# Shared walk helper for the projection phase's unit loop, and a selectable peel depth for the attention phase's batch loop

A Trainium2 kernel in raw Bass, reviewed for correctness before it was run.

## The reference

~~~python
import numpy as np
import jax
import jax.numpy as jnp
def _softmax(x, axis=-1):
    return jax.nn.softmax(x, axis=axis)
def _gelu(x):
    return jax.nn.gelu(x, approximate=True)
def _silu(x):
    return jax.nn.silu(x)
def _sigmoid(x):
    return jax.nn.sigmoid(x)
def _layernorm(x, axis=-1, eps=1e-05):
    m = jnp.mean(x, axis=axis, keepdims=True)
    v = jnp.var(x, axis=axis, keepdims=True)
    return (x - m) / jnp.sqrt(v + eps)
def _scatter_add(tgt, idx, src, axis=0):
    return tgt.at[idx].add(src)
def _segment_sum(src, seg, n):
    return jax.ops.segment_sum(src, seg, n)
kernel_name = 'mk_xattn_ffn_d1_seqx_r4_064692'
def setup_inputs(seed: int=0):
    np.random.seed(seed)
    _w = jnp.asarray
    def _rec_inputs():
        import jax
        import jax.numpy as jnp
        _rk = jax.random.key(seed)
        x = -0.0003929 + 0.9999 * jax.random.normal(jax.random.fold_in(_rk, 1), (16, 256, 256), jnp.float32)
        _lenS = 256 - jax.random.randint(jax.random.fold_in(_rk, 7), (16,), 0, max(1, 256 // 4) + 1, jnp.int32)
        _lenS2 = 256 - jax.random.randint(jax.random.fold_in(_rk, 8), (16,), 0, max(1, 256 // 4) + 1, jnp.int32)
        _ctx_768P = jax.random.normal(jax.random.fold_in(_rk, 11), (16, 16, 192), jnp.float32)
        _ctx_768c = jax.random.dirichlet(jax.random.fold_in(_rk, 511), 0.3 * jnp.ones((16,), jnp.float32), (16, 256))
        _ctx_768t = jnp.einsum('bsk,bkd->bsd', _ctx_768c, _ctx_768P)
        _ctx_768t = _ctx_768t * jax.lax.rsqrt(jnp.mean(jnp.square(_ctx_768t)) + 1e-12) * 0.953939
        ctx_768 = 2.09791e-05 + 1.00001 * (_ctx_768t + 0.3 * jax.random.normal(jax.random.fold_in(_rk, 611), (16, 256, 192), jnp.float32))
        return (x, ctx_768)
    x, ctx_768 = _rec_inputs()
    def _L0_xattn_setup():
        import jax, jax.numpy as jnp
        import numpy as np
        EMBED_DIM = 256
        HIDDEN_DIM = 256
        NUM_HEADS = 16
        CONTEXT_DIM = 192
        HEAD_DIM = EMBED_DIM // NUM_HEADS
        SCALE = HEAD_DIM ** (-0.5)
        def _split_heads(x):
            b, n, _ = x.shape
            return x.reshape(b, n, NUM_HEADS, -1).transpose(0, 2, 1, 3)
        key = jax.random.key(seed)
        ks = jax.random.split(key, 7)
        B, N, M = (4, 1024, 256)
        tokens = jax.random.normal(ks[0], (B, N, HIDDEN_DIM), dtype=jnp.float32)
        context = jax.random.normal(ks[1], (B, M, CONTEXT_DIM), dtype=jnp.float32)
        Wq = jax.random.normal(ks[2], (HIDDEN_DIM, EMBED_DIM), dtype=jnp.float32) * HIDDEN_DIM ** (-0.5)
        Wk = jax.random.normal(ks[3], (CONTEXT_DIM, EMBED_DIM), dtype=jnp.float32) * CONTEXT_DIM ** (-0.5)
        Wv = jax.random.normal(ks[4], (CONTEXT_DIM, HIDDEN_DIM), dtype=jnp.float32) * CONTEXT_DIM ** (-0.5)
        Wo = jax.random.normal(ks[5], (HIDDEN_DIM, HIDDEN_DIM), dtype=jnp.float32) * HIDDEN_DIM ** (-0.5)
        bo = jax.random.normal(ks[6], (HIDDEN_DIM,), dtype=jnp.float32) * 0.01
        return {'tokens': tokens, 'context': context, 'Wq': Wq, 'Wk': Wk, 'Wv': Wv, 'Wo': Wo, 'bo': bo}
    _L0_xattn_all = _L0_xattn_setup()
    _L0_xattn_in = {k: v for k, v in _L0_xattn_all.items() if k in ('Wq', 'Wk', 'Wv', 'Wo', 'bo')}
    del _L0_xattn_all
    def _L0_ffn_setup():
        import jax, jax.numpy as jnp
        import numpy as np
        DIM = 256
        HIDDEN = 768
        SCALE = 1.0 / 127.0
        def _dequant(w_int, dtype):
            return w_int.astype(dtype) * jnp.asarray(SCALE, dtype)
        key = jax.random.key(seed)
        k_x, k_g, k_u, k_d = jax.random.split(key, 4)
        x = jax.random.normal(k_x, (4, 512, DIM), dtype=jnp.float32)
        w_gate = jax.random.randint(k_g, (HIDDEN, DIM), -127, 128, dtype=jnp.int32)
        w_up = jax.random.randint(k_u, (HIDDEN, DIM), -127, 128, dtype=jnp.int32)
        w_down = jax.random.randint(k_d, (DIM, HIDDEN), -127, 128, dtype=jnp.int32)
        return {'x': x, 'w_gate': w_gate, 'w_up': w_up, 'w_down': w_down}
    _L0_ffn_all = _L0_ffn_setup()
    _L0_ffn_in = {k: v for k, v in _L0_ffn_all.items() if k in ('w_gate', 'w_up', 'w_down')}
    del _L0_ffn_all
    return {'x': x, 'ctx_768': ctx_768, 'L0_xattn_Wq': _L0_xattn_in['Wq'], 'L0_xattn_Wk': _L0_xattn_in['Wk'], 'L0_xattn_Wv': _L0_xattn_in['Wv'], 'L0_xattn_Wo': _L0_xattn_in['Wo'], 'L0_xattn_bo': _L0_xattn_in['bo'], 'L0_ffn_w_gate': _L0_ffn_in['w_gate'], 'L0_ffn_w_up': _L0_ffn_in['w_up'], 'L0_ffn_w_down': _L0_ffn_in['w_down']}
def reference(x, ctx_768, L0_xattn_Wq, L0_xattn_Wk, L0_xattn_Wv, L0_xattn_Wo, L0_xattn_bo, L0_ffn_w_gate, L0_ffn_w_up, L0_ffn_w_down):
    import jax
    import jax.numpy as jnp
    def _L0_xattn_ref(tokens, context, Wq, Wk, Wv, Wo, bo):
        import jax, jax.numpy as jnp
        import numpy as np
        EMBED_DIM = 256
        HIDDEN_DIM = 256
        NUM_HEADS = 16
        CONTEXT_DIM = 192
        HEAD_DIM = EMBED_DIM // NUM_HEADS
        SCALE = HEAD_DIM ** (-0.5)
        def _split_heads(x):
            b, n, _ = x.shape
            return x.reshape(b, n, NUM_HEADS, -1).transpose(0, 2, 1, 3)
        Q = _split_heads(tokens @ Wq)
        K = _split_heads(context @ Wk)
        V = _split_heads(context @ Wv)
        scores = jnp.einsum('bhnd,bhmd->bhnm', Q, K) * SCALE
        attn = jax.nn.softmax(scores, axis=-1)
        out = jnp.einsum('bhnm,bhmd->bhnd', attn, V)
        b, h, n, d = out.shape
        out = out.transpose(0, 2, 1, 3).reshape(b, n, h * d)
        return out @ Wo + bo
    def _L0_ffn_ref(x, w_gate, w_up, w_down):
        import jax, jax.numpy as jnp
        import numpy as np
        DIM = 256
        HIDDEN = 768
        SCALE = 1.0 / 127.0
        def _dequant(w_int, dtype):
            return w_int.astype(dtype) * jnp.asarray(SCALE, dtype)
        wg = _dequant(w_gate, x.dtype)
        wu = _dequant(w_up, x.dtype)
        wd = _dequant(w_down, x.dtype)
        gate = jnp.einsum('bsd,hd->bsh', x, wg)
        up = jnp.einsum('bsd,hd->bsh', x, wu)
        h = jax.nn.silu(gate) * up
        return jnp.einsum('bsh,dh->bsd', h, wd)
    x = x + _L0_xattn_ref(_layernorm(x, axis=-1), ctx_768, L0_xattn_Wq, L0_xattn_Wk, L0_xattn_Wv, L0_xattn_Wo, L0_xattn_bo)
    x = x + _L0_ffn_ref(_layernorm(x, axis=-1), L0_ffn_w_gate, L0_ffn_w_up, L0_ffn_w_down)
    return x
_drawn_inputs = setup_inputs
def setup_inputs(seed=0):
    import zlib
    import numpy as np
    out = dict(_drawn_inputs(seed))
    spreads = {}
    factors = {'L0_xattn_bo': 4.235}
    for name, (base, spread) in spreads.items():
        noise = np.random.default_rng([zlib.crc32(name.encode()), seed]).standard_normal(out[name].shape)
        drawn = base * np.exp(spread * noise) if base else spread * noise
        out[name] = jnp.asarray(drawn.astype(out[name].dtype))
    for name, factor in factors.items():
        out[name] = (out[name] * factor).astype(out[name].dtype)
    return out
~~~

## The kernel before

This version passed the check below.

Parts that the change does not touch are left out, as marked.

~~~python
import concourse.bass as bass
from concourse import mybir
from contextlib import ExitStack
F32 = mybir.dt.float32
F16 = mybir.dt.float16
I32 = mybir.dt.int32
ALU = mybir.AluOpType
ACT = mybir.ActivationFunctionType
AXX = mybir.AxisListType.X
B, N, D = 16, 256, 256
C = 192
H, HD = 16, 16
FF = 768
P = 128
PAIRS = H // 2
GROUPS = H // 4
U = 512
NU = B * N // U
UT = U // P
TILES = B * N // P
DK = D // P
FT = FF // P
EPS = 1e-5
WS = 16.0
SC = float(HD) ** -0.5
HS = 1.0 / 16.0
W_SCALE = 1.0 / 127.0
INT_EXACT = 2048.0
ROW_ZERO, ROW_MAX = 3 * HD, 3 * HD + 1
RING = 4
def early(u):
    return isinstance(u, int) and u < 2
def block_program(nc, x, ctx_t, wq, wk, wv, wo, bo, wg, wu, wd, out):
    stack = ExitStack()
    with stack:
        def sb(name, shape, dt, where=stack):
            return where.enter_context(nc.sbuf_tensor(name, shape, dt))
        def sem(name, where=stack):
            return where.enter_context(nc.semaphore(name))
# ... lines 40 to 46 left out
        q_dram = nc.dram_tensor("q_split", (B, 2, 2, P, N), F16, kind="Internal").ap()
        k_dram = nc.dram_tensor("k_split", (B, 2, 2, P, N), F16, kind="Internal").ap()
# ... lines 49 to 63 left out
def project(nc, x, ctx_t, wq, wk, wv, wo, bo, x1, ident, half, eps, bo_bc, wo_h, wo_l, q_dram, k_dram,
            v_all, q_stack, k_stack, v_pad):
    stack = ExitStack()
    with stack:
        def sb(name, shape, dt):
            return stack.enter_context(nc.sbuf_tensor(name, shape, dt))
        def sem(name):
            return stack.enter_context(nc.semaphore(name))
# ... lines 72 to 90 left out
        ps_x = stack.enter_context(nc.psum_tensor("ps_x", [P, DK, U], F32))
        ps_q = stack.enter_context(nc.psum_tensor("ps_q", [P, 2, U], F32))
        ps_k = stack.enter_context(nc.psum_tensor("ps_k", [P, 2, U], F32))
        ps_v = stack.enter_context(nc.psum_tensor("ps_v", [P, 2, U], F32))
# ... lines 95 to 101 left out
        w_hi, w_lo = sem("w_hi"), sem("w_lo")
        stats_done, mv_done, var_done, rstd_done, xn_done = (sem(n) for n in (
            "stats_done", "mv_done", "var_done", "rstd_done", "xn_done"))
        ctx_split = sem("ctx_split")
        ones_made, k_zeroed, ones_loaded = sem("ones_made"), sem("k_zeroed"), sem("ones_loaded")
        xt_ready, xt_hi, xt_lo = sem("xt_ready"), sem("xt_hi"), sem("xt_lo")
        q_ready, q_hi, q_lo = sem("q_ready"), sem("q_hi"), sem("q_lo")
        k_ready, k_hi, k_lo = sem("k_ready"), sem("k_hi"), sem("k_lo")
        v_ready, v_copied = sem("v_ready"), sem("v_copied")
        block = stack.enter_context(nc.Block())
        @block.sync
        def _(sp):
            def load_unit(u, s, turn):
                if turn is not None:
                    sp.wait_ge(x_loaded[s], 16 * turn)
                sp.dma_start(x1[:, bass.ds(UT * u, UT), :],
                             x[bass.ds(U * u, U), :].rearrange("(t p) d -> p t d", p=P)).then_inc(x_loaded[s], 16)
            def load_ctx(u, s):
                src = ctx_t[bass.ds(2 * u, 2), :, :].rearrange("b c t -> c b t")
                sp.dma_start(ctx_raw[s][:, 0, :].rearrange("c (b t) -> c b t", b=2),
                             src[0:P]).then_inc(ctx_loaded[s], 16)
                sp.dma_start(ctx_raw[s][0:C - P, 1, :].rearrange("c (b t) -> c b t", b=2),
                             src[P:C]).then_inc(ctx_loaded[s], 16)
            def store_unit(u, s):
                sp.wait_ge(k_hi, u + 1)
                sp.dma_start(k_dram[bass.ds(2 * u, 2), :, 0].rearrange("b e p t -> p (b e) t"),
                             k_h[s][:].rearrange("p b e t -> p (b e) t")).then_inc(k_stored[s], 16)
                sp.wait_ge(k_lo, 2 * u + 2)
                sp.dma_start(k_dram[bass.ds(2 * u, 2), :, 1].rearrange("b e p t -> p (b e) t"),
                             k_l[s][:].rearrange("p b e t -> p (b e) t")).then_inc(k_stored[s], 16)
                sp.wait_ge(q_hi, u + 1)
                sp.dma_start(q_dram[bass.ds(2 * u, 2), :, 0].rearrange("b e p t -> p (b e) t"),
                             q_h[s][:].rearrange("p b e t -> p (b e) t")).then_inc(q_stored[s], 16)
                sp.wait_ge(q_lo, 2 * u + 2)
                sp.dma_start(q_dram[bass.ds(2 * u, 2), :, 1].rearrange("b e p t -> p (b e) t"),
                             q_l[s][:].rearrange("p b e t -> p (b e) t")).then_inc(q_stored[s], 16)
            load_unit(0, 0, None)
            load_ctx(0, 0)
            for raw, src in ((w_raw[2], wk), (w_raw[3], wv)):
                sp.dma_start(raw[:, 0, :], src[0:P, :]).then_inc(w_loaded, 16)
                sp.dma_start(raw[0:C - P, 1, :], src[P:C, :]).then_inc(w_loaded, 16)
            sp.dma_start(w_raw[0][:], wq.rearrange("(k p) n -> p k n", p=P)).then_inc(w_loaded, 16)
            load_unit(1, 1, None)
            load_ctx(1, 1)
            sp.dma_start(w_raw[1][:], wo.rearrange("(k p) n -> p k n", p=P)).then_inc(w_loaded, 16)
            sp.dma_start(bo_bc[:], bo.partition_broadcast(P)).then_inc(bo_loaded, 16)
            sp.wait_ge(ones_made, 1)
            for r in range(RING):
                sp.wait_ge(k_zeroed, r + 1)
                sp.dma_start(k_stack[r][ROW_MAX:ROW_MAX + 65:64],
                             ones[:].unsqueeze(1).to_broadcast([2, PAIRS, N])).then_inc(ones_loaded, 16)
            with sp.Fori(0, NU // 2 - 1) as j:
                for s in range(2):
                    load_unit(2 * j + s + 2, s, j + 1)
                    sp.wait_ge(ctx_split, 4 * (2 * j + s) + 4)
                    load_ctx(2 * j + s + 2, s)
                    store_unit(2 * j + s, s)
            store_unit(NU - 2, 0)
            store_unit(NU - 1, 1)
            sp.wait_ge(bo_loaded, 16)
            sp.wait_ge(ones_loaded, 16 * RING)
            for s in range(2):
                sp.wait_ge(q_stored[s], 32 * NU // 2)
                sp.wait_ge(k_stored[s], 32 * NU // 2)
        @block.gpsimd
        def _(pool):
            nc.gpsimd.memset(ident[:], 0.0).then_inc(ident_zero, 1)
            pool.wait_ge(ident_zero, 1)
            nc.gpsimd.affine_select(out=ident[:], in_=ident[:], compare_op=ALU.not_equal, fill=1.0, base=0,
                                    pattern=[[-1, P]], channel_multiplier=1).then_inc(consts_ready, 1)
            nc.gpsimd.memset(half[:], -0.5).then_inc(consts_ready, 1)
            nc.gpsimd.memset(eps[:], EPS).then_inc(consts_ready, 1)
            pool.wait_ge(consts_ready, 3)
            for r in range(RING):
                nc.gpsimd.memset(v_pad[r][:, :, :, HD:HD + 1], 1.0)
                nc.gpsimd.memset(v_pad[r][:, :, :, HD + 1:32], 0.0)
            def rstd_unit(u, s):
                pool.wait_ge(mv_done, u + 1)
                if not (isinstance(u, int) and u == 0):
                    pool.wait_ge(rstd_done, u)
                nc.gpsimd.tensor_tensor(var_eps[:], mean_var[s][:, :, 1], eps[:], ALU.add).then_inc(var_done, 1)
                pool.wait_ge(var_done, u + 1)
                nc.gpsimd.tensor_tensor(rstd[s][:], var_eps[:], half[:], ALU.pow).then_inc(rstd_done, 1)
            def split_ctx(u, s):
                for k, rows in ((0, P), (1, C - P)):
                    nc.gpsimd.tensor_copy(ctx_h[s][0:rows, k, :], ctx_raw[s][0:rows, k, :]).then_inc(ctx_split, 1)
                    pool.wait_ge(ctx_split, 4 * u + 2 * k + 1)
                    nc.gpsimd.tensor_tensor(ctx_l[s][0:rows, k, :], ctx_raw[s][0:rows, k, :],
                                            ctx_h[s][0:rows, k, :], ALU.subtract).then_inc(ctx_split, 1)
            pool.wait_ge(ctx_loaded[0], 32)
            split_ctx(0, 0)
            rstd_unit(0, 0)
            rstd_unit(1, 1)
            pool.wait_ge(ctx_loaded[1], 32)
            split_ctx(1, 1)
            for r in range(RING):
                nc.gpsimd.memset(q_stack[r][:].rearrange("p a t -> p (a t)").bitcast(I32), 0)
            with pool.Fori(0, NU // 2 - 1) as j:
                for s in range(2):
                    pool.wait_ge(ctx_loaded[s], 32 * (j + 2))
                    pool.wait_ge(v_ready, 2 * j + s + 1)
                    rstd_unit(2 * j + s + 2, s)
                    split_ctx(2 * j + s + 2, s)
        @block.vector
        def _(dve):
            def stats_unit(u, s, turn):
                dve.wait_ge(x_loaded[s], 16 * (turn + 1))
                if not early(u):
                    dve.wait_ge(mv_done, u - 1)
                    dve.wait_ge(xn_done, u - 1)
                    dve.wait_ge(rstd_done, u - 1)
                for t in range(UT):
                    last = nc.vector.bn_stats(stats[s][:, t, :], x1[:, bass.ds(UT * u + t, 1), :].rearrange("p a d -> p (a d)"))
                last.then_inc(stats_done, 1)
            def aggregate_unit(u, s):
                for t in range(UT):
                    last = nc.vector.bn_aggr(mean_var[s][:, t, :], stats[s][:, t, :])
                last.then_inc(mv_done, 1)
            def normalise_unit(u, s, turn):
                dve.wait_ge(rstd_done, u + 1)
                if not early(u):
                    dve.wait_ge(xt_ready, u - 1)
                for t in range(UT):
                    last = nc.vector.tensor_scalar(xn[s][:, t, :], x1[:, bass.ds(UT * u + t, 1), :].rearrange("p a d -> p (a d)"),
                                                   mean_var[s][:, t, 0:1], rstd[s][:, t:t + 1],
                                                   ALU.subtract, ALU.mult)
                last.then_inc(xn_done, 1)
            def low(dst, ps, hi, scale, done):
                nc.vector.scalar_tensor_tensor(out=dst, in0=ps, scalar=scale, in1=hi,
                                               op0=ALU.mult, op1=ALU.subtract).then_inc(done, 1)
            def xt_low(u, s):
                dve.wait_ge(xt_hi, u + 1)
                low(xt_l[s][:], ps_x[:], xt_h[s][:], 1.0, xt_lo)
            def k_low(u, s, turn):
                dve.wait_ge(k_hi, u + 1)
                if not early(u):
                    dve.wait_ge(k_stored[s], 32 * turn)
                for e in range(2):
                    low(k_l[s][:, :, e], ps_k[:, e].rearrange("p (b t) -> p b t", b=2), k_h[s][:, :, e], 1.0 / WS, k_lo)
            def q_low(u, s, turn):
                dve.wait_ge(q_hi, u + 1)
                if not early(u):
# ... lines 244 to 249 left out
            for n, (raw, hi, lo) in enumerate(((w_raw[2], wk_h, wk_l), (w_raw[3], wv_h, wv_l),
                                               (w_raw[0], wq_h, wq_l), (w_raw[1], wo_h, wo_l))):
                if n == 2:
                    stats_unit(0, 0, 0)
                    dve.wait_ge(stats_done, 1)
                    aggregate_unit(0, 0)
                rows = C - P if n < 2 else P
                dve.wait_ge(w_hi, 2 * n + 2)
                low(lo[:, 0, :], raw[:, 0, :], hi[:, 0, :], WS, w_lo)
                low(lo[0:rows, 1, :], raw[0:rows, 1, :], hi[0:rows, 1, :], WS, w_lo)
                if n == 2:
                    normalise_unit(0, 0, 0)
                    stats_unit(1, 1, 0)
                    dve.wait_ge(stats_done, 2)
                    aggregate_unit(1, 1)
                    xt_low(0, 0)
            with dve.Fori(0, NU // 2 - 1) as j:
                for s in range(2):
                    u = 2 * j + s
                    normalise_unit(u + 1, 1 - s, j + s)
                    stats_unit(u + 2, s, j + 1)
                    dve.wait_ge(stats_done, u + 3)
                    k_low(u, s, j)
                    aggregate_unit(u + 2, s)
                    q_low(u, s, j)
                    xt_low(u + 1, 1 - s)
            last = NU - 2
            normalise_unit(last + 1, 1, NU // 2 - 1)
            k_low(last, 0, NU // 2 - 1)
            q_low(last, 0, NU // 2 - 1)
            xt_low(last + 1, 1)
            k_low(last + 1, 1, NU // 2 - 1)
            q_low(last + 1, 1, NU // 2 - 1)
        @block.scalar
        def _(act):
            def xt_high(u, s, turn):
                act.wait_ge(xt_ready, u + 1)
                if not early(u):
                    act.wait_ge(q_ready, u - 1)
                nc.scalar.activation(xt_h[s][:], ps_x[:], ACT.Copy).then_inc(xt_hi, 1)
            def k_high(u, s, turn):
                act.wait_ge(k_ready, u + 1)
                if not early(u):
                    act.wait_ge(k_stored[s], 32 * turn)
                nc.scalar.activation(k_h[s][:].rearrange("p b e t -> p e b t"),
                                     ps_k[:].rearrange("p e (b t) -> p e b t", b=2), ACT.Copy, scale=1.0 / WS).then_inc(k_hi, 1)
            def q_high(u, s, turn):
                act.wait_ge(q_ready, u + 1)
                if not early(u):
                    act.wait_ge(q_stored[s], 32 * turn)
                nc.scalar.activation(q_h[s][:].rearrange("p b e t -> p e b t"),
                                     ps_q[:].rearrange("p e (b t) -> p e b t", b=2), ACT.Copy, scale=SC / WS).then_inc(q_hi, 1)
            def v_copy(u):
                act.wait_ge(v_ready, u + 1)
                nc.scalar.activation(v_all[:, bass.ds(UT * u, UT), :].rearrange("p t n -> p (t n)"),
                                     ps_v[:].rearrange("p a b -> p (a b)"), ACT.Copy, scale=1.0 / WS).then_inc(v_copied, 1)
            for n, (raw, hi) in enumerate(((w_raw[2], wk_h), (w_raw[3], wv_h), (w_raw[0], wq_h), (w_raw[1], wo_h))):
                rows = C - P if n < 2 else P
                act.wait_ge(w_loaded, 96)
                nc.scalar.activation(hi[:, 0, :], raw[:, 0, :], ACT.Copy, scale=WS).then_inc(w_hi, 1)
                nc.scalar.activation(hi[0:rows, 1, :], raw[0:rows, 1, :], ACT.Copy, scale=WS).then_inc(w_hi, 1)
            xt_high(0, 0, 0)
            with act.Fori(0, NU // 2 - 1) as j:
                for s in range(2):
                    u = 2 * j + s
                    k_high(u, s, j)
                    q_high(u, s, j)
                    xt_high(u + 1, 1 - s, j + s)
                    v_copy(u)
            last = NU - 2
            k_high(last, 0, NU // 2 - 1)
            q_high(last, 0, NU // 2 - 1)
            xt_high(last + 1, 1, NU // 2 - 1)
            v_copy(last)
            k_high(last + 1, 1, NU // 2 - 1)
            q_high(last + 1, 1, NU // 2 - 1)
            v_copy(last + 1)
        @block.tensor
        def _(pe):
            def transpose_x(u, s, first):
                pe.wait_ge(xn_done, u + 1)
                if not first:
                    pe.wait_ge(xt_lo, u)
                for k in range(DK):
                    for t in range(UT):
                        last = nc.tensor.transpose(ps_x[:, k, P * t:P * (t + 1)], xn[s][:, t, P * k:P * (k + 1)], ident[:])
                last.then_inc(xt_ready, 1)
            def project_q(u, s, first):
                pe.wait_ge(xt_lo, u + 1)
                if not first:
# ... lines 340 to 346 left out
                last.then_inc(q_ready, 1)
            def project_k(u, s, first):
                pe.wait_ge(ctx_split, 4 * u + 4)
                if not first:
                    pe.wait_ge(k_lo, 2 * u)
# ... lines 352 to 357 left out
                last.then_inc(k_ready, 1)
            def project_v(u, s, first):
                if not first:
                    pe.wait_ge(v_copied, u)
                for t in range(UT):
                    for n, (v, w) in enumerate(((ctx_h, wv_h), (ctx_h, wv_l), (ctx_l, wv_h))):
                        for k, rows in ((0, P), (1, C - P)):
                            last = nc.tensor.matmul(ps_v[:, t // 2, D * (t % 2):D * (t % 2 + 1)],
                                                    v[s][0:rows, k, P * t:P * (t + 1)], w[0:rows, k, :],
                                                    start=(n + k == 0), stop=(n == 2 and k == DK - 1))
                last.then_inc(v_ready, 1)
            pe.wait_ge(consts_ready, 3)
            pe.wait_ge(w_lo, 6)
            transpose_x(0, 0, True)
            project_k(0, 0, True)
            project_q(0, 0, True)
            transpose_x(1, 1, False)
            project_v(0, 0, True)
            with pe.Fori(0, NU // 2 - 1) as j:
                for s in (1, 0):
                    u = 2 * j + 2 - s
                    project_k(u, s, False)
                    project_q(u, s, False)
                    transpose_x(u + 1, 1 - s, False)
                    project_v(u, s, False)
            project_k(NU - 1, 1, False)
            project_q(NU - 1, 1, False)
            project_v(NU - 1, 1, False)
def attend(nc, x1, ident, bo_bc, wo_h, wo_l, q_dram, k_dram, v_all, q_stack, k_stack, v_pad,
           wg, wu, wd, w32, w16, w_large):
    stack = ExitStack()
    with stack:
        def sb(name, shape, dt):
            return stack.enter_context(nc.sbuf_tensor(name, shape, dt))
        def sem(name):
            return stack.enter_context(nc.semaphore(name))
        probs = [sb(f"probs{i}", [P, 2, 2, 2, N], F32) for i in range(2)]
# ... lines 395 to 401 left out
        ps_s = [stack.enter_context(nc.psum_tensor(f"ps_s{i}", [P, 2, 2, N], F32)) for i in range(2)]
        ps_m = [stack.enter_context(nc.psum_tensor(f"ps_m{i}", [P, 2, N], F32)) for i in range(2)]
        ps_o = stack.enter_context(nc.psum_tensor("ps_o", [P, 2 * N], F32))
        ps_c = stack.enter_context(nc.psum_tensor("ps_c", [P, 512], F32))
# ... lines 406 to 412 left out
        head_scored, head_reduced = sem("head_scored"), sem("head_reduced")
        max_transposed, max_copied = sem("max_transposed"), sem("max_copied")
        pair_scored, pair_exp = sem("pair_scored"), sem("pair_exp")
        pv_ready, pv_copied = sem("pv_ready"), sem("pv_copied")
        back_ready, recip_done, normed = sem("back_ready"), sem("recip_done"), sem("normed")
        ot_ready, ot_hi, ot_lo = sem("ot_ready"), sem("ot_hi"), sem("ot_lo")
        wo_ready, res_done = sem("wo_ready"), sem("res_done")
        LOOPS = 3
        QK_DMAS = 8
        def walk(eng, step):
            step(0, 0, lambda d: d // RING, lambda d: d >= 0)
            with eng.Fori(0, LOOPS) as j:
                for k in range(1, RING + 1):
                    step(RING * j + k, k, lambda d: j + (k + d) // RING, lambda d: True)
            for i in range(LOOPS * RING + 1, B + 1):
                step(i, i, lambda d: (i + d) // RING, lambda d: i + d < B)
        block = stack.enter_context(nc.Block())
        @block.sync
        def _(sp):
            def load_qk(b, r):
                for e in range(2):
                    def rows(a, first, n):
                        return a[r][64 * e + first:64 * e + first + n].rearrange("r p t -> r (p t)")
                    q_src = q_dram[bass.ds(b, 1), e].rearrange("b l (r p) t -> (b l r) (p t)", p=PAIRS)
# ... lines 437 to 441 left out
            def load_max(b, r):
                sp.wait_ge(max_copied, b + 1)
                for e in range(2):
                    sp.dma_start(q_stack[r][64 * e + ROW_MAX:64 * e + ROW_MAX + 1, :, :],
                                 max_t[r % 2][H * e:H * (e + 1), :]).then_inc(max_loaded[r], 16)
            def step(i, r, turn, has):
                if has(3) and has(-1):
                    sp.wait_ge(pair_scored, PAIRS * i)
                    load_qk(i + 3, (r + 3) % RING)
                if has(1):
                    load_max(i + 1, (r + 1) % RING)
            for b in range(3):
                load_qk(b, b)
            load_max(0, 0)
            load_qk(3, 3)
            for n, w in enumerate((wg, wu, wd)):
                sp.dma_start(w32[n][:].bitcast(I32), w.rearrange("(k p) n -> p k n", p=P)).then_inc(w_loaded[n], 16)
            walk(sp, step)
            for r in range(RING):
                sp.wait_ge(qk_loaded[r], 16 * QK_DMAS * B // RING)
                sp.wait_ge(max_loaded[r], 32 * B // RING)
        @block.gpsimd
        def _(pool):
            def pad_v(b, r):
                nc.gpsimd.tensor_copy(v_pad[r][:, :, :, 0:HD],
                                      v_all[:, bass.ds(2 * b, 2), :].rearrange("p t (h d) -> p t h d", h=H)).then_inc(v_padded, 1)
            def add_bo(b):
                for t in range(2):
                    tile = x1[:, bass.ds(2 * b + t, 1), :].rearrange("p a d -> p (a d)")
                    nc.gpsimd.tensor_tensor(tile, tile, bo_bc[:], ALU.add).then_inc(bo_added, 1)
            def step(i, r, turn, has):
                if has(3) and has(-1):
                    pool.wait_ge(pv_ready, GROUPS * i)
                if has(2):
                    add_bo(i + 2)
# ... lines 477 to 480 left out
            for b in range(3):
                pad_v(b, b)
            for b in range(2):
                add_bo(b)
            for n in range(3):
                pool.wait_ge(w_loaded[n], 16)
                nc.gpsimd.tensor_copy(w32[n][:], w32[n][:].bitcast(I32)).then_inc(w_made, 1)
                pool.wait_ge(w_made, 2 * n + 1)
                nc.gpsimd.tensor_copy(w16[n][:], w32[n][:]).then_inc(w_made, 1)
            walk(pool, step)
            pool.wait_ge(w_max_done, 4)
            nc.gpsimd.partition_all_reduce(w_top[:], w_max[:, 3:4], P, bass.bass_isa.ReduceOp.max).then_inc(w_flag, 1)
            pool.wait_ge(w_flag, 1)
            nc.gpsimd.tensor_scalar(w_large[:], w_top[:], INT_EXACT, None, ALU.is_gt).then_inc(w_flag, 1)
            pool.wait_ge(w_flag, 2)
        @block.vector
        def _(dve):
            def reduce_pair(b, r, p, first):
                for e in range(2):
# ... lines 500 to 503 left out
                    nc.vector.tensor_reduce(neg_max[r % 2][:, col:col + 2], ps_m[e][:], AXX, ALU.max,
                                            negate=True).then_inc(head_reduced, 1)
            def normalise(b, h):
                dve.wait_ge(back_ready, 2 * b + h + 1)
# ... lines 508 to 518 left out
            def residual(b):
# ... lines 520 to 522 left out
                nc.vector.scalar_tensor_tensor(out=tiles, in0=ps_c[:], scalar=1.0 / WS, in1=tiles,
                                               op0=ALU.mult, op1=ALU.add).then_inc(res_done, 1)
            def step(i, r, turn, has):
                for p in range(PAIRS):
                    if 4 <= p < 7 and has(0) and not has(1):
                        dve.wait_ge(w_made, 2 * (p - 4) + 1)
                        w = w32[p - 4][:]
                        nc.vector.tensor_reduce(w_max[:, p - 4:p - 3], w.rearrange("p k n -> p (k n)"), AXX, ALU.max,
                                                apply_absolute_value=True).then_inc(w_max_done, 1)
                    if p == 7 and has(0) and not has(1):
                        dve.wait_ge(w_max_done, 3)
# ... lines 534 to 541 left out
                        if p == 3:
                            ot_low(i - 1)
                        if p == 5:
                            residual(i - 1)
            dve.wait_ge(max_cleared, 2)
            for p in range(PAIRS):
                reduce_pair(0, 0, p, True)
            for p in range(4):
                reduce_pair(1, 1, p, True)
            walk(dve, step)
        @block.scalar
        def _(act):
            def exp_pair(b, p, first):
                g = p // 2
                act.wait_ge(pair_scored, PAIRS * b + p + 1)
                if p % 2 == 0 and not (first and g < 2):
                    act.wait_ge(pv_ready, GROUPS * b + g - 1)
                nc.scalar.activation(probs[g % 2][:, p % 2].rearrange("p e k q -> p (e k q)"),
                                     ps_s[p % 2][:].rearrange("p e k q -> p (e k q)"), ACT.Exp).then_inc(pair_exp, 1)
            def copy_pv(b, g, first):
                act.wait_ge(pv_ready, GROUPS * b + g + 1)
                if g == 0 and not first:
                    act.wait_ge(back_ready, 2 * b)
                nc.scalar.activation(o_t[:, g, :], ps_o[:, 0:N], ACT.Copy).then_inc(pv_copied, 1)
            def ot_high(b, first):
                act.wait_ge(ot_ready, b + 1)
                if not first:
                    act.wait_ge(wo_ready, b)
                nc.scalar.activation(ot_h[:].rearrange("p k t -> p (k t)"), ps_c[:], ACT.Copy).then_inc(ot_hi, 1)
            def copy_max(b, r, turn):
                act.wait_ge(max_transposed, b + 1)
                if turn is not None:
                    act.wait_ge(max_loaded[(r + 2) % RING], 32 * turn)
                nc.scalar.activation(max_t[r % 2][:], ps_c[0:2 * H, 0:P], ACT.Copy).then_inc(max_copied, 1)
            def step(i, r, turn, has):
                for p in range(PAIRS):
                    if p == 0 and has(-1):
                        copy_pv(i - 1, 3, False)
                    if has(0):
                        if p in (2, 4, 6):
                            copy_pv(i, p // 2 - 1, not has(-1))
                        exp_pair(i, p, not has(-1))
                    if p == 3 and has(-1):
                        ot_high(i - 1, not has(-2))
                    if p == 4 and has(1):
                        copy_max(i + 1, (r + 1) % RING, turn(-1) + 1 if has(-1) else None)
            copy_max(0, 0, None)
            walk(act, step)
        @block.tensor
        def _(pe):
            def score_for_max(b, r, turn, p, first):
                if p == 0:
                    pe.wait_ge(qk_loaded[r], 16 * QK_DMAS * (turn + 1))
                for e in range(2):
                    if not (first and p == 0):
                        pe.wait_ge(head_reduced, H * b + 2 * p + e - 1)
                    rows = slice(64 * e, 64 * e + ROW_ZERO + 1)
                    for h in range(2):
                        last = nc.tensor.matmul(ps_m[e][:, h, :], q_stack[r][rows, p, P * h:P * (h + 1)],
                                                k_stack[r][rows, p, :], start=True, stop=True)
                    last.then_inc(head_scored, 1)
            def score_pair(b, r, turn, p, first):
# ... lines 604 to 646 left out
            def project_o(b, maxima):
# ... lines 648 to 655 left out
                last.then_inc(wo_ready, 1)
            def step(i, r, turn, has):
                for p in range(PAIRS):
                    if p < 4 and has(1):
# ... lines 660 to 677 left out
                        project_o(i - 1, has(1))
                    if p in (2, 4, 6) and has(0):
                        weigh_values(i, r % RING, p // 2 - 1, not has(-1))
            for p in range(PAIRS):
                score_for_max(0, 0, 0, p, True)
            for p in range(4):
                if p == 1:
                    transpose_max(0, 0, True)
                score_for_max(1, 1, 0, p, False)
            walk(pe, step)
def feed(nc, out, x1, ident, half, eps, w32, w16, w_large):
    stack = ExitStack()
    with stack:
        def sb(name, shape, dt):
            return stack.enter_context(nc.sbuf_tensor("feed_" + name, shape, dt))
        def sem(name):
            return stack.enter_context(nc.semaphore("feed_" + name))
        stats = [sb(f"stats{i}", [P, UT, 6], F32) for i in range(2)]
        mean_var = [sb(f"mean_var{i}", [P, UT, 2], F32) for i in range(2)]
# ... lines 697 to 706 left out
        ps_x = stack.enter_context(nc.psum_tensor("feed_ps_x", [P, DK, U], F32))
        ps_g = [stack.enter_context(nc.psum_tensor(f"ps_g{i}", [P, U], F32)) for i in range(2)]
        ps_u = [stack.enter_context(nc.psum_tensor(f"ps_u{i}", [P, U], F32)) for i in range(2)]
        ps_y = stack.enter_context(nc.psum_tensor("ps_y", [P, UT, D], F32))
# ... lines 711 to 716 left out
        stored = [sem(f"stored{i}") for i in range(2)]
        def walk(eng, step):
            for u in range(2):
                step(u, u % 2, lambda d: u + d >= 0)
# ... lines 721 to 727 left out
        def _(sp):
            def step(u, s, has):
                sp.wait_ge(y_done, u + 1)
                sp.dma_start(out[bass.ds(U * u, U), :].rearrange("(t p) d -> p t d", p=P),
# ... lines 732 to 735 left out
        @block.gpsimd
        def _(pool):
            def rstd_unit(u, s):
                pool.wait_ge(mv_done, u + 1)
                nc.gpsimd.tensor_tensor(var_eps[:], mean_var[s][:, :, 1], eps[:], ALU.add).then_inc(var_done, 1)
                pool.wait_ge(var_done, u + 1)
                nc.gpsimd.tensor_tensor(rstd[s][:], var_eps[:], half[:], ALU.pow).then_inc(rstd_done, 1)
                pool.wait_ge(rstd_done, u + 1)
            def step(u, s, has):
                if has(2):
                    rstd_unit(u + 2, s)
# ... lines 747 to 750 left out
        def _(dve):
            def stats_unit(u, s, first):
                if not first:
                    dve.wait_ge(mv_done, u - 1)
# ... lines 755 to 759 left out
            def aggregate_unit(u, s):
                for t in range(UT):
                    last = nc.vector.bn_aggr(mean_var[s][:, t, :], stats[s][:, t, :])
                last.then_inc(mv_done, 1)
            def normalise_unit(u, s, first):
                dve.wait_ge(rstd_done, u + 1)
                if not first:
# ... lines 767 to 771 left out
                last.then_inc(xn_done, 1)
            def xt_low(u, s):
                dve.wait_ge(xt_hi, u + 1)
                nc.vector.tensor_tensor(xt_l[s][:], ps_x[:], xt_h[s][:], ALU.subtract).then_inc(xt_lo, 1)
# ... lines 776 to 786 left out
            def residual(u):
                dve.wait_ge(y_ready, u + 1)
                tiles = x1[:, bass.ds(UT * u, UT), :].rearrange("p t d -> p (t d)")
                nc.vector.scalar_tensor_tensor(out=tiles, in0=ps_y[:].rearrange("p t d -> p (t d)"),
                                               scalar=W_SCALE / HS, in1=tiles,
                                               op0=ALU.mult, op1=ALU.add).then_inc(y_done, 1)
            def step(u, s, has):
                for f in range(FT):
                    hidden(u, s, f, not has(-2))
# ... lines 796 to 818 left out
        @block.scalar
        def _(act):
            def xt_copy(u, s, first):
                act.wait_ge(xt_ready, u + 1)
                if not first:
                    act.wait_ge(gu_ready, FT * (u - 1))
                nc.scalar.activation(xt_f[s][:], ps_x[:], ACT.Copy).then_inc(xt_full, 1)
                nc.scalar.activation(xt_h[s][:], ps_x[:], ACT.Copy).then_inc(xt_hi, 1)
            def gate_silu(u, f, first):
                act.wait_ge(gu_ready, FT * u + f + 1)
                if not (first and f < 2):
                    act.wait_ge(hid_done, FT * u + f - 1)
                nc.scalar.activation(silu[f % 2][:], ps_g[f % 2][:], ACT.Silu, scale=W_SCALE).then_inc(silu_done, 1)
            def hidden_high(u, s, f, first):
                act.wait_ge(hid_done, FT * u + f + 1)
                if f == 0 and not first:
                    act.wait_ge(y_ready, u - 1)
                    act.wait_ge(hid_lo, FT * (u - 1))
                nc.scalar.activation(hid_h[s][:, f, :], hid_f[s][:, f, :], ACT.Copy).then_inc(hid_hi, 1)
            def step(u, s, has):
                for f in range(FT):
                    gate_silu(u, f, not has(-1))
# ... lines 841 to 848 left out
        def _(pe):
# ... lines 850 to 880 left out
            def whole(split):
                def step(u, s, has):
                    for f in range(FT):
                        gate_up(u, s, f, not has(-1), split)
# ... lines 885 to 896 left out
def kernel(**inputs):
# ... lines 898 to 917 left out
    args = [nc.dram_tensor(k, a.shape, _mybir.dt.from_np(a.dtype), kind="ExternalInput").ap()
            for k, a in arrays.items()]
    out = nc.dram_tensor("out_0_dram", (B * N, D), _mybir.dt.float32, kind="ExternalOutput").ap()
# ... lines 921 to 924 left out
~~~

## The change

Each engine in `project` used to spell out its own `Fori` loop, with any first trips or last units written out beside it. The change replaces these with one `walk(eng, step)` that peels two units, loops over the middle ones and peels the last two, with `has(d)` saying whether unit `u + d` exists. In `attend`, `walk` takes a `start`, so that vector, scalar and tensor peel two batches while sync and gpsimd still peel one. The order of work on every engine is meant to stay as it was, with first-use conditions decided when the program is built.

~~~diff
--- before.py
+++ after.py
@@ -107,14 +107,20 @@
         xt_ready, xt_hi, xt_lo = sem("xt_ready"), sem("xt_hi"), sem("xt_lo")
         q_ready, q_hi, q_lo = sem("q_ready"), sem("q_hi"), sem("q_lo")
         k_ready, k_hi, k_lo = sem("k_ready"), sem("k_hi"), sem("k_lo")
         v_ready, v_copied = sem("v_ready"), sem("v_copied")
+        def walk(eng, step):
+            for u in range(2):
+                step(u, u, 0, lambda d: u + d >= 0)
+            with eng.Fori(1, NU // 2 - 1) as j:
+                for s in range(2):
+                    step(2 * j + s, s, j, lambda d: True)
+            for u in range(NU - 2, NU):
+                step(u, u % 2, u // 2, lambda d: u + d < NU)
         block = stack.enter_context(nc.Block())
         @block.sync
         def _(sp):
-            def load_unit(u, s, turn):
-                if turn is not None:
-                    sp.wait_ge(x_loaded[s], 16 * turn)
+            def load_unit(u, s):
                 sp.dma_start(x1[:, bass.ds(UT * u, UT), :],
                              x[bass.ds(U * u, U), :].rearrange("(t p) d -> p t d", p=P)).then_inc(x_loaded[s], 16)
             def load_ctx(u, s):
                 src = ctx_t[bass.ds(2 * u, 2), :, :].rearrange("b c t -> c b t")
@@ -134,31 +140,31 @@
                              q_h[s][:].rearrange("p b e t -> p (b e) t")).then_inc(q_stored[s], 16)
                 sp.wait_ge(q_lo, 2 * u + 2)
                 sp.dma_start(q_dram[bass.ds(2 * u, 2), :, 1].rearrange("b e p t -> p (b e) t"),
                              q_l[s][:].rearrange("p b e t -> p (b e) t")).then_inc(q_stored[s], 16)
-            load_unit(0, 0, None)
+            load_unit(0, 0)
             load_ctx(0, 0)
             for raw, src in ((w_raw[2], wk), (w_raw[3], wv)):
                 sp.dma_start(raw[:, 0, :], src[0:P, :]).then_inc(w_loaded, 16)
                 sp.dma_start(raw[0:C - P, 1, :], src[P:C, :]).then_inc(w_loaded, 16)
             sp.dma_start(w_raw[0][:], wq.rearrange("(k p) n -> p k n", p=P)).then_inc(w_loaded, 16)
-            load_unit(1, 1, None)
+            load_unit(1, 1)
             load_ctx(1, 1)
             sp.dma_start(w_raw[1][:], wo.rearrange("(k p) n -> p k n", p=P)).then_inc(w_loaded, 16)
             sp.dma_start(bo_bc[:], bo.partition_broadcast(P)).then_inc(bo_loaded, 16)
             sp.wait_ge(ones_made, 1)
             for r in range(RING):
                 sp.wait_ge(k_zeroed, r + 1)
                 sp.dma_start(k_stack[r][ROW_MAX:ROW_MAX + 65:64],
                              ones[:].unsqueeze(1).to_broadcast([2, PAIRS, N])).then_inc(ones_loaded, 16)
-            with sp.Fori(0, NU // 2 - 1) as j:
-                for s in range(2):
-                    load_unit(2 * j + s + 2, s, j + 1)
-                    sp.wait_ge(ctx_split, 4 * (2 * j + s) + 4)
-                    load_ctx(2 * j + s + 2, s)
-                    store_unit(2 * j + s, s)
-            store_unit(NU - 2, 0)
-            store_unit(NU - 1, 1)
+            def step(u, s, turn, has):
+                if has(2):
+                    sp.wait_ge(x_loaded[s], 16 * turn + 16)
+                    load_unit(u + 2, s)
+                    sp.wait_ge(ctx_split, 4 * u + 4)
+                    load_ctx(u + 2, s)
+                store_unit(u, s)
+            walk(sp, step)
             sp.wait_ge(bo_loaded, 16)
             sp.wait_ge(ones_loaded, 16 * RING)
             for s in range(2):
                 sp.wait_ge(q_stored[s], 32 * NU // 2)
@@ -195,14 +201,15 @@
             pool.wait_ge(ctx_loaded[1], 32)
             split_ctx(1, 1)
             for r in range(RING):
                 nc.gpsimd.memset(q_stack[r][:].rearrange("p a t -> p (a t)").bitcast(I32), 0)
-            with pool.Fori(0, NU // 2 - 1) as j:
-                for s in range(2):
-                    pool.wait_ge(ctx_loaded[s], 32 * (j + 2))
-                    pool.wait_ge(v_ready, 2 * j + s + 1)
-                    rstd_unit(2 * j + s + 2, s)
-                    split_ctx(2 * j + s + 2, s)
+            def step(u, s, turn, has):
+                if has(2):
+                    pool.wait_ge(ctx_loaded[s], 32 * turn + 64)
+                    pool.wait_ge(v_ready, u + 1)
+                    rstd_unit(u + 2, s)
+                    split_ctx(u + 2, s)
+            walk(pool, step)
         @block.vector
         def _(dve):
             def stats_unit(u, s, turn):
                 dve.wait_ge(x_loaded[s], 16 * (turn + 1))
@@ -216,9 +223,9 @@
             def aggregate_unit(u, s):
                 for t in range(UT):
                     last = nc.vector.bn_aggr(mean_var[s][:, t, :], stats[s][:, t, :])
                 last.then_inc(mv_done, 1)
-            def normalise_unit(u, s, turn):
+            def normalise_unit(u, s):
                 dve.wait_ge(rstd_done, u + 1)
                 if not early(u):
                     dve.wait_ge(xt_ready, u - 1)
                 for t in range(UT):
@@ -257,33 +264,29 @@
                 dve.wait_ge(w_hi, 2 * n + 2)
                 low(lo[:, 0, :], raw[:, 0, :], hi[:, 0, :], WS, w_lo)
                 low(lo[0:rows, 1, :], raw[0:rows, 1, :], hi[0:rows, 1, :], WS, w_lo)
                 if n == 2:
-                    normalise_unit(0, 0, 0)
+                    normalise_unit(0, 0)
                     stats_unit(1, 1, 0)
                     dve.wait_ge(stats_done, 2)
                     aggregate_unit(1, 1)
                     xt_low(0, 0)
-            with dve.Fori(0, NU // 2 - 1) as j:
-                for s in range(2):
-                    u = 2 * j + s
-                    normalise_unit(u + 1, 1 - s, j + s)
-                    stats_unit(u + 2, s, j + 1)
+            def step(u, s, turn, has):
+                if has(1):
+                    normalise_unit(u + 1, 1 - s)
+                if has(2):
+                    stats_unit(u + 2, s, turn + 1)
                     dve.wait_ge(stats_done, u + 3)
-                    k_low(u, s, j)
+                k_low(u, s, turn)
+                if has(2):
                     aggregate_unit(u + 2, s)
-                    q_low(u, s, j)
+                q_low(u, s, turn)
+                if has(1):
                     xt_low(u + 1, 1 - s)
-            last = NU - 2
-            normalise_unit(last + 1, 1, NU // 2 - 1)
-            k_low(last, 0, NU // 2 - 1)
-            q_low(last, 0, NU // 2 - 1)
-            xt_low(last + 1, 1)
-            k_low(last + 1, 1, NU // 2 - 1)
-            q_low(last + 1, 1, NU // 2 - 1)
+            walk(dve, step)
         @block.scalar
         def _(act):
-            def xt_high(u, s, turn):
+            def xt_high(u, s):
                 act.wait_ge(xt_ready, u + 1)
                 if not early(u):
                     act.wait_ge(q_ready, u - 1)
                 nc.scalar.activation(xt_h[s][:], ps_x[:], ACT.Copy).then_inc(xt_hi, 1)
@@ -307,24 +310,16 @@
                 rows = C - P if n < 2 else P
                 act.wait_ge(w_loaded, 96)
                 nc.scalar.activation(hi[:, 0, :], raw[:, 0, :], ACT.Copy, scale=WS).then_inc(w_hi, 1)
                 nc.scalar.activation(hi[0:rows, 1, :], raw[0:rows, 1, :], ACT.Copy, scale=WS).then_inc(w_hi, 1)
-            xt_high(0, 0, 0)
-            with act.Fori(0, NU // 2 - 1) as j:
-                for s in range(2):
-                    u = 2 * j + s
-                    k_high(u, s, j)
-                    q_high(u, s, j)
-                    xt_high(u + 1, 1 - s, j + s)
-                    v_copy(u)
-            last = NU - 2
-            k_high(last, 0, NU // 2 - 1)
-            q_high(last, 0, NU // 2 - 1)
-            xt_high(last + 1, 1, NU // 2 - 1)
-            v_copy(last)
-            k_high(last + 1, 1, NU // 2 - 1)
-            q_high(last + 1, 1, NU // 2 - 1)
-            v_copy(last + 1)
+            xt_high(0, 0)
+            def step(u, s, turn, has):
+                k_high(u, s, turn)
+                q_high(u, s, turn)
+                if has(1):
+                    xt_high(u + 1, 1 - s)
+                v_copy(u)
+            walk(act, step)
         @block.tensor
         def _(pe):
             def transpose_x(u, s, first):
                 pe.wait_ge(xn_done, u + 1)
@@ -368,22 +363,15 @@
                 last.then_inc(v_ready, 1)
             pe.wait_ge(consts_ready, 3)
             pe.wait_ge(w_lo, 6)
             transpose_x(0, 0, True)
-            project_k(0, 0, True)
-            project_q(0, 0, True)
-            transpose_x(1, 1, False)
-            project_v(0, 0, True)
-            with pe.Fori(0, NU // 2 - 1) as j:
-                for s in (1, 0):
-                    u = 2 * j + 2 - s
-                    project_k(u, s, False)
-                    project_q(u, s, False)
+            def step(u, s, turn, has):
+                project_k(u, s, not has(-1))
+                project_q(u, s, not has(-1))
+                if has(1):
                     transpose_x(u + 1, 1 - s, False)
-                    project_v(u, s, False)
-            project_k(NU - 1, 1, False)
-            project_q(NU - 1, 1, False)
-            project_v(NU - 1, 1, False)
+                project_v(u, s, not has(-1))
+            walk(pe, step)
 def attend(nc, x1, ident, bo_bc, wo_h, wo_l, q_dram, k_dram, v_all, q_stack, k_stack, v_pad,
            wg, wu, wd, w32, w16, w_large):
     stack = ExitStack()
     with stack:
@@ -418,14 +406,15 @@
         ot_ready, ot_hi, ot_lo = sem("ot_ready"), sem("ot_hi"), sem("ot_lo")
         wo_ready, res_done = sem("wo_ready"), sem("res_done")
         LOOPS = 3
         QK_DMAS = 8
-        def walk(eng, step):
-            step(0, 0, lambda d: d // RING, lambda d: d >= 0)
+        def walk(eng, start, step):
+            for i in range(start):
+                step(i, i, lambda d: (i + d) // RING, lambda d: i + d >= 0)
             with eng.Fori(0, LOOPS) as j:
-                for k in range(1, RING + 1):
+                for k in range(start, start + RING):
                     step(RING * j + k, k, lambda d: j + (k + d) // RING, lambda d: True)
-            for i in range(LOOPS * RING + 1, B + 1):
+            for i in range(start + LOOPS * RING, B + 1):
                 step(i, i, lambda d: (i + d) // RING, lambda d: i + d < B)
         block = stack.enter_context(nc.Block())
         @block.sync
         def _(sp):
@@ -455,9 +444,9 @@
             load_max(0, 0)
             load_qk(3, 3)
             for n, w in enumerate((wg, wu, wd)):
                 sp.dma_start(w32[n][:].bitcast(I32), w.rearrange("(k p) n -> p k n", p=P)).then_inc(w_loaded[n], 16)
-            walk(sp, step)
+            walk(sp, 1, step)
             for r in range(RING):
                 sp.wait_ge(qk_loaded[r], 16 * QK_DMAS * B // RING)
                 sp.wait_ge(max_loaded[r], 32 * B // RING)
         @block.gpsimd
@@ -486,9 +475,9 @@
                 pool.wait_ge(w_loaded[n], 16)
                 nc.gpsimd.tensor_copy(w32[n][:], w32[n][:].bitcast(I32)).then_inc(w_made, 1)
                 pool.wait_ge(w_made, 2 * n + 1)
                 nc.gpsimd.tensor_copy(w16[n][:], w32[n][:]).then_inc(w_made, 1)
-            walk(pool, step)
+            walk(pool, 1, step)
             pool.wait_ge(w_max_done, 4)
             nc.gpsimd.partition_all_reduce(w_top[:], w_max[:, 3:4], P, bass.bass_isa.ReduceOp.max).then_inc(w_flag, 1)
             pool.wait_ge(w_flag, 1)
             nc.gpsimd.tensor_scalar(w_large[:], w_top[:], INT_EXACT, None, ALU.is_gt).then_inc(w_flag, 1)
@@ -547,9 +536,9 @@
             for p in range(PAIRS):
                 reduce_pair(0, 0, p, True)
             for p in range(4):
                 reduce_pair(1, 1, p, True)
-            walk(dve, step)
+            walk(dve, 2, step)
         @block.scalar
         def _(act):
             def exp_pair(b, p, first):
                 g = p // 2
@@ -585,9 +574,9 @@
                         ot_high(i - 1, not has(-2))
                     if p == 4 and has(1):
                         copy_max(i + 1, (r + 1) % RING, turn(-1) + 1 if has(-1) else None)
             copy_max(0, 0, None)
-            walk(act, step)
+            walk(act, 2, step)
         @block.tensor
         def _(pe):
             def score_for_max(b, r, turn, p, first):
                 if p == 0:
@@ -683,9 +672,9 @@
             for p in range(4):
                 if p == 1:
                     transpose_max(0, 0, True)
                 score_for_max(1, 1, 0, p, False)
-            walk(pe, step)
+            walk(pe, 2, step)
 def feed(nc, out, x1, ident, half, eps, w32, w16, w_large):
     stack = ExitStack()
     with stack:
         def sb(name, shape, dt):
~~~

## The check

The check is the build for the chip, then a run in the instruction-level simulator with its race detector on. The run must end, and the outputs must be finite and agree with the reference within bounds. The ways it can end:

A. it passes
B. a data race: two accesses to the same memory (SBUF, PSUM or DRAM) that nothing orders, a PSUM bank conflict among them
C. a semaphore race: a wait that different increments can meet, or an increment or clear that is not ordered with a wait and can change what the wait sees
D. deadlock or hang: instructions wait on each other for ever, whether the build finds the cycle, the simulator stops, or the run times out
E. NaN or inf turns up in an output or on the way
F. wrong values: finite, but they differ from the reference by more than the check allows
G. a read of memory that was never written or still holds another tile's data, or an access out of bounds
H. the build refuses the kernel: no space, an operand or instruction that the hardware rules do not allow, or a check of the builder such as low-precision accumulation
I. the chip stops the program with an error

## The review, before the run

The main risk is that an engine's instruction stream changes: a unit dropped or repeated, a wait value shifted, or a first-use wait removed where it mattered.

**Unit coverage in `project`.** NU = 8. The head gives u = 0, 1. `Fori(1, NU // 2 - 1)` gives j = 1, 2, so u = 2 to 5. The tail gives u = 6, 7 with turn 3. Each unit appears once, with `s` equal to its parity. This reads the second argument as an exclusive end, which the old `Fori(0, 3)` covering u = 0 to 5 also fits.

**Sync.** `x_loaded[s] >= 16 * turn + 16` equals the old `16 * (j + 1)`. Loads run for u + 2 = 2 to 7, because `has(2)` is false at 6 and 7. `load_ctx` still follows `ctx_split >= 4u + 4`, so `ctx_raw[s]` is not overwritten early. All eight `store_unit` calls remain, so the final `32 * NU // 2` = 128 per semaphore is met: 4 units × 2 DMAs × 16.

**GpSimd.** `32 * turn + 64` equals `32 * (j + 2)`. `v_ready >= u + 1` still protects `ctx_h[s]` and `ctx_l[s]`, because `project_k` and `project_v` of u come earlier on the tensor engine.

**Vector.** The order stays normalise(u+1), stats(u+2), k_low(u), aggregate(u+2), q_low(u), xt_low(u+1). `stats_unit(u + 2, s, turn + 1)` waits for `x_loaded` 16(turn+2), as before. The tail reproduces the old sequence of 6, then 7.

**Waits now skipped by `early(u)`.** Units 0 and 1 are now Python ints. The dropped waits are `k_stored[s]` and `q_stored[s]` at 32·0, plus `xt_ready >= 0` and `q_ready >= 0` for unit 1. All had value zero and ordered nothing. Unit 2 still gets `xt_ready >= 1`, `q_ready >= 1` and `k_stored[0] >= 32`.

**Tensor.** `not has(-1)` is true only at u = 0. The old loop `s in (1, 0)` with `u = 2 * j + 2 - s` ran 1 to 6, so the new order is identical. For `ps_x`, `transpose_x(u+1)` waits `xt_lo >= u + 1`, and `xt_low` follows `xt_hi`, so both readers have finished. The Trainium skill's PSUM page makes overlapping access by two engines to one bank and quadrant an error; these semaphores still separate them. `ps_v` keeps `v_copied >= u`.

**`attend`, start = 1.** It peels i = 0, loops i = 1 to 12 and ends with 13 to 16, exactly as before. Sync and gpsimd need this: their `has(3)` must become false at i = 13.

**`attend`, start = 2.** It peels 0 and 1, loops k = 2 to 5 (i = 2 to 13) and ends with 14 to 16. At i = 13 the constant `True` is right for offsets up to 2 (batch 15). The visible vector, scalar and tensor code uses at most `has(1)`. The prologue scores batch 0 and half of batch 1, so a lookahead of two is expected.

The slot index reaches k = 5. `(r + 1) % RING`, `r % RING` and `r % 2` handle it, and the old tail already passed r = 13 to 16. `turn(d) = j + (k + d) // RING` equals (i+d)//4. For `copy_max` at i = 13, turn(-1)+1 = 2+1+1 = 4, and the old tail gave 12//4+1 = 4.

At i = 1, `has(-2)` is now false. `ot_high(0, True)` therefore skips `wo_ready >= 0`, which was empty. `has(-1)` remains true, so `copy_max(2, 2, 1)` still waits 32 on `max_loaded[0]`. The weight maxima still run only at i = 15, through `has(0) and not has(1)`.

**Other points.** The lambdas are called inside the same iteration, so late binding does no harm. All five `walk` calls in `attend` pass `start`. Different peel depths are harmless because each engine loops alone and semaphore counts only grow. Static slices at peeled units use forms already built for other static units. Arithmetic, dtypes, tiles and matmul flags are untouched.

Least trust: the left-out vector and tensor step lines in `attend`, at i = 1 and i = 13, where the meaning of `has` changed. Any use of `has(3)` there would break, but the visible structure gives no reason for one.

Chances: A 93%, B 1.5%, C 1%, D 1.5%, E 0.3%, F 1%, G 0.7%, H 0.8%, I 0.2%.

Forecast: A

## The result

The version passed the check.

## Why

The check passed. The change keeps each engine's visible work order, and the only visible waits it drops had the value zero. No other version of this change is shown, so the slips below are counted from the code and were not run.

**Units in `project`.** NU = 8. The head runs units 0 and 1. `with eng.Fori(1, NU // 2 - 1) as j:` gives j = 1 and 2, so units 2 to 5, and the tail runs 6 and 7. `sp.wait_ge(q_stored[s], 32 * NU // 2)` needs 128 per slot, which is four units times two stores times 16. Had the loop still begun at 0, units 0 and 1 would have run a second time.

**Input slots.** `sp.wait_ge(x_loaded[s], 16 * turn + 16)` equals the old `16 * (j + 1)`. It keeps one load at a time on each `x_loaded` semaphore. With `16 * turn`, unit 2's load could have been issued while unit 0's was still in flight on the same semaphore, and `stats_unit` could then have read a count made up from both. `ctx_loaded[s]` is awaited at `32 * turn + 64`: 64 at unit 0 (units 0 and 2) and 128 at unit 5 (units 1, 3, 5 and 7). `pool.wait_ge(v_ready, u + 1)` still guards the reuse of `ctx_h[s]` and `ctx_l[s]`.

**Dropped waits.** Units 0 and 1 are now plain integers, so `early(u)` is true for them. This removes `k_stored[s]` and `q_stored[s]` at 32·0, `xt_ready` at 0 and `q_ready` at 0. Unit 2 keeps its real waits, such as `k_stored[0]` at 32. Had `early` covered unit 2, `k_high` would have lost its explicit wait for the store of `k_h[0]`.

**Tensor order.** `not has(-1)` is true only at unit 0, as in the old prologue. `transpose_x(u + 1, 1 - s, False)` waits `xt_lo` at u + 1. That count follows `xt_hi`, so both readers of `ps_x` are done before it is written again.

**Peel depth in `attend`.** With start 2 the loop runs i = 2 to 13, and every `has` there returns `True`. That is right at i = 13 for an offset up to 2, which is batch 15. Sync and gpsimd test `has(3)`, which at i = 13 would mean batch 16 of 16. They keep `walk(sp, 1, step)` and `walk(pool, 1, step)`, where i = 13 falls in the tail and `has(3)` is false. With start 2, sync would have called `load_qk(16, 0)`, beyond the end of `q_dram`.

**Ring counts.** At i = 13, k = 5 and j = 2. `copy_max` works on batch 14 in ring slot 6 % 4 = 2, and waits `max_loaded[0]` at 32·4 = 128. Batches 0, 4, 8 and 12 supply exactly that, and batch 12 was the last user of `max_t[0]`. At i = 1 it waits `max_loaded[0]` at 32, for batch 0. `ot_high(0, True)` now skips only `wo_ready` at 0.

**What the evidence leaves open.** Some lines of the `attend` steps are left out. The pass shows that the whole ran clean, but not how each of those lines uses `has` or `turn`.

## On a chip

The simulator pass was not repeated on a chip, so real timing and the engines' activation accuracy remain untested there. By the code, the change adds no instruction kind, and the visible waits it removes are all at zero. The Trainium skill's PSUM page warns that two engines in one bank and quadrant at the same time raise an error on silicon; in the visible code, semaphore waits keep the engines that share a PSUM tile apart, and the change leaves those waits as they were except where the value was zero.

## The review in hindsight

The forecast was right. The step that decided it was listing the unit or batch indices of the head, loop and tail for both `walk` helpers, then reading each wait at those indices. It stated that the `early(u)` waits now dropped "had value zero and ordered nothing", and it found that unit 2 keeps its real ones.

The strongest single point was the peel depth. The review saw that a loop body with `has` fixed to `True` is safe only up to a lookahead of two at i = 13, and that sync and gpsimd, which test `has(3)`, keep start 1. It also worked `copy_max` out to 4 turns against the old tail. It did not go on to check that `max_loaded[0]` is the semaphore of batch 12, the last user of that buffer, but the number it relied on is correct.

Its least-trusted place, the left-out step lines in `attend`, was a fair choice, since the meaning of `has` changes there at i = 1 and i = 13.

## What to carry to other kernels

When hand-written prologues and epilogues are folded into one helper, list the indices that the head, loop and tail run, and compare each engine's order and wait values at the seams with the old ones. If the loop body treats "does u + d exist" as constantly true, check the largest lookahead any engine uses at the loop's last trip and the largest look-back at its first; an engine with a longer lookahead needs its loop to end earlier, which here, with the trip count fixed, means a shallower head peel. When peeled trips become build-time integers, check that each wait this removes had the value zero.
